# A change to a kernel

A Trainium2 kernel in raw Bass. Each change is traced through the code before it is run; then its result is given, and at the end why.

## The inputs

From the reference program:

~~~python
kernel_name = 'mk_decoder_postln_d1_seqx_r4_000eb5'
~~~

The reference program's inputs, by name, type and shape:

~~~text
x: float32 [1, 2048, 256]
ctx_1024: float32 [1, 1601, 256]
L0_attn_Wq: float32 [256, 512]
L0_attn_Wk: float32 [256, 512]
L0_attn_Wv: float32 [256, 512]
L0_attn_Wo: float32 [512, 256]
L0_attn_bo: float32 [256]
L0_xattn_Wq: float32 [256, 256]
L0_xattn_bq: float32 [256]
L0_xattn_Wk: float32 [256, 256]
L0_xattn_bk: float32 [256]
L0_xattn_Wv: float32 [256, 256]
L0_xattn_bv: float32 [256]
L0_xattn_Wo: float32 [256, 256]
L0_xattn_bo: float32 [256]
L0_ffn_gate_w: float32 [16, 256]
L0_ffn_w1: float32 [16, 128, 256]
L0_ffn_w3: float32 [16, 128, 256]
L0_ffn_w2: float32 [16, 256, 128]
L0_ffn_sw1: float32 [128, 256]
L0_ffn_sw3: float32 [128, 256]
L0_ffn_sw2: float32 [256, 128]
~~~

## The kernel

This version passes the check below. Parts that the changes do not touch are left out, as marked.

~~~python
from contextlib import ExitStack
import concourse.bass as bass
from concourse import mybir
F32 = mybir.dt.float32
BF16 = mybir.dt.bfloat16
F32R = mybir.dt.float32r
I32 = mybir.dt.int32
U32 = mybir.dt.uint32
ALU = mybir.AluOpType
ACT = mybir.ActivationFunctionType
X = mybir.AxisListType.X
XY = mybir.AxisListType.XY
P = 128
SEQ, DIM = 2048, 256
KEYS = 1601
TILES = SEQ // P
CHUNK = 512
CHUNKS = SEQ // CHUNK
TPC = CHUNK // P
DK = DIM // P
# ... lines 21 to 24 left out
C_HEADS, C_DH = 16, 16
C_SCALE = C_DH ** -0.5
GROUP = 4
GROUPS = C_HEADS // GROUP
# ... lines 29 to 31 left out
SPLIT = 3
LEVELS = 2
SROWS = SPLIT * C_DH
MROW = P // 2 - 1
Q_LEVEL = (0, 1, 0)
K_LEVEL = (0, 0, 1)
SIDES = 2
HALF = P // SIDES
PAIRS = GROUP // SIDES
MAIN = KEYS // CHUNK
REST = -(-(KEYS - MAIN * CHUNK) // 2) * 2
PIECES = MAIN + 1
UNITS = TPC * PAIRS * MAIN + PAIRS
PER_STEP = UNITS // KT
LEAD = KT + 2
# ... lines 47 to 53 stand in the diff
MOVE_NUM_AT = 3
INVERT_AT = 6
MOVE_DEN_AT = 7
DEN = CHUNK * GROUP // P
EXPERTS, HID, TOPK = 16, 128, 4
# ... lines 59 to 62 left out
BATCHES = 2
TOKEN_TILES = (GATE_FIRST, TILES - GATE_FIRST)
FIRST_TOKEN = (0, GATE_FIRST)
# ... lines 66 to 74 stand in the diff
STAGE_HALF = tuple(n // 2 for n in STAGE_TILES)
ROUND = float(2 ** 23)
BELOW = 12
# ... lines 78 to 94 left out
def buffer(G):
    return (G + 1) % GROUPS
assert max(SLOT_TILES) <= P and X_SLOTS % Y_SLOTS == 0
assert len(WORK) == TILES + ALL_SLOTS
assert LASTK > 0 and REST * TPC <= CHUNK and UNITS == PER_STEP * KT
def decoder_layer(nc, a, out):
    with ExitStack() as ctx:
# ... lines 102 to 105 left out
        kparts_d = nc.dram_tensor("kparts_d", (LEVELS, DIM, KEYS), F32).ap()
        qparts_d = nc.dram_tensor("qparts_d", (LEVELS, DIM, SEQ), F32).ap()
        sorted_d = [nc.dram_tensor(f"sorted_d{b}", (SLOT_TILES[b] * P, ROW), F32).ap() for b in range(BATCHES)]
        given_d = [nc.dram_tensor(f"given_d{b}", (TOKEN_TILES[0] * P * TOPK + X_SLOTS * P, DIM), F32).ap()
# ... lines 110 to 142 left out
        logits, probs, zero_gate, gate_work = (
            sb(name, [P, TILES, EXPERTS]) for name in ("logits", "probs", "zero_gate", "gate_work"))
# ... lines 145 to 149 left out
        before = sb("before", [P, P], F32R)
# ... lines 151 to 154 left out
        which = sb("which", [P, TILES, TOPK])
# ... lines 156 to 168 left out
        qf = r2(3584, DK * CHUNK)
        qpart = r2(4608, LEVELS * DK * CHUNK).bitcast(F32R).rearrange("p (k n) -> p k n", k=LEVELS)
# ... lines 171 to 178 left out
        kstack = sb("kstack", [P, C_HEADS // SIDES, KEYS], F32R)
# ... lines 180 to 196 left out
        num_c = sb("num_c", [P, DK, CHUNK])
        den_c = sb("den_c", [P, DK, CHUNK])
        x2T = sb("x2T", [P, DK, CHUNK])
# ... lines 200 to 207 left out
        one_hot = sb("one_hot", [P, STAGE_TILES[0], TOPK, EXPERTS])
        rank = sb("rank", [P, STAGE_TILES[0] + 1, EXPERTS])
# ... lines 210 to 214 left out
        def sems(*names):
            return [sem(n) for n in names]
        ld_xT = sems(*(f"ld_xT{n}" for n in range(CHUNKS)))
        ld_wk, ld_w, ld_x, ld_ctx, ld_bias, idle_ready = sems("ld_wk", "ld_w", "ld_x", "ld_ctx", "ld_bias", "idle_ready")
        (consts_ready, zeros_ready, x_biased, kT_ready, kmax_ready, k_exp, xk_ready, xk_copied, ekT_ready,
         ek_copied, ctx_ready, ctx_copied, fold_ready, fold_copied) = sems(
            "consts_ready", "zeros_ready", "x_biased", "kT_ready", "kmax_ready", "k_exp", "xk_ready",
            "xk_copied", "ekT_ready", "ek_copied", "ctx_ready", "ctx_copied", "fold_ready", "fold_copied")
# ... lines 223 to 229 stand in the diff
            "b_var", "b_rstd", "x1_ready", "x1T_ready", "x1T_copied", "qp_ready", "qf_copied", "q_split",
            "q_written")
        q_stacked = sems(*(f"q_stacked{g}" for g in range(GROUPS)))
        (max_scores, max_read, neg_ready, max_stacked, ring_full, ring_read,
         pv_done, num_copied, num_moved, den_in, attn_ready, den_ready, den_written, den_moved, last_attn_ready, max_written, co_ready, co_read, c_var,
         c_rstd, x2_ready) = sems(
            "max_scores", "max_read", "neg_ready", "max_stacked", "ring_full", "ring_read",
            "pv_done", "num_copied", "num_moved", "den_in", "attn_ready", "den_ready", "den_written", "den_moved", "last_attn_ready", "max_written", "co_ready", "co_read",
            "c_var", "c_rstd", "x2_ready")
        gate_centred, gate_exp, zero_ready, chosen_ready, slots_ready, owner_ready = sems(
            "gate_centred", "gate_exp", "zero_ready", "chosen_ready", "slots_ready", "owner_ready")
        cleared_rows, sorted_cleared, x1_biased = sems("cleared_rows", "sorted_cleared", "x1_biased")
        scattered = [sems(f"scattered{s}a", f"scattered{s}b") for s in range(STAGES)]
        ld_we = sems(*(f"ld_we{n}" for n in range(EXPERTS // 4)))
        ld_ws = sem("ld_ws")
        ld_in = sems(*(f"ld_in{n}" for n in range(X_SLOTS)))
        y_stored = sems(*(f"y_stored{n}" for n in range(Y_SLOTS)))
        ld_given = sems(*(f"ld_given{n}" for n in range(G_SLOTS)))
        x2T_ready, x2T_copied, logits_ready, logits_copied, rank_ready, rank_copied = sems(
            "x2T_ready", "x2T_copied", "logits_ready", "logits_copied", "rank_ready",
            "rank_copied")
        (xT_ready, xT_copied, h_ready, tanh_ready, silu_ready, act_ready, actT_ready, actT_copied,
         y_done, y_copied, shared_added, combined, d_var, d_rstd, out_ready, out_written) = sems(
# ... lines 253 to 259 left out
        STEPS = CHUNKS * GROUPS * KT
        CHUNK_STEPS = GROUPS * KT
        def units_until(step):
            return min(CHUNKS * GROUPS * UNITS, PER_STEP * (step + 1 + LEAD))
        EXTRA = {}
        PROJ_AT = (12, 15, 18, 21)
        for c in range(CHUNKS - 1):
# ... lines 267 to 278 stand in the diff
        STEP_SLOT = [0]
        for step in range(STEPS):
            STEP_SLOT.append(STEP_SLOT[-1] + GROUP + (step in EXTRA))
        def slot(s, j):
            return STEP_SLOT[s] + j
        LAST_GROUP = KT * (CHUNKS * GROUPS - 1)
        WIDE_FROM = STEP_SLOT[LAST_GROUP]
        WIDE_RING = tuple((WIDE_FROM + k) % 3 for k in range(3)) + (4, 5, 6, 7)
        assert units_until(LAST_GROUP - 3) == CHUNKS * GROUPS * UNITS
# ... lines 288 to 293 left out
        def extra_slot(what, arg):
            step = next(k for k, v in EXTRA.items() if v == (what, arg))
            return slot(step, GROUP)
        def unit_bank(u):
            if u < ONE_PAIR:
                return 6
            return (0 if u < UNITS else 4, 6)[u % 2]
# ... lines 301 to 304 left out
        def queries_at(i):
            c, f = divmod(i - QUERIES_AT, TPC)
            return [(c, f)] if 0 <= c < CHUNKS and f < DK else []
        def units_at(i):
            return [2 * (i - FIRST_UNIT_AT) + n for n in range(2)] if i >= FIRST_UNIT_AT else [None, None]
        LAST = {6: ("proj", 0), 8: ("proj", 1), 10: ("proj", 2), 12: ("proj", 3), 16: ("x2T", 0), 17: ("x2T", 1),
                20: ("logits", 0), 29: ("rank", 0)}
        IN_TURN = []
        for i in range(-AHEAD, len(WORK) + BEHIND):
            if i in LAST:
                IN_TURN.append(LAST[i])
            if i + AHEAD < len(WORK):
                IN_TURN.append(("tile", i + AHEAD))
        def turn_bank(what, k):
            return bank(4 + IN_TURN.index((what, k)) % 2)
        def shared_until(i):
            return sum(kind == "shared" for kind, _ in WORK[:i])
        def experts_until(i):
            return sum(kind == "expert" for kind, _ in WORK[:i])
# ... lines 324 to 332 stand in the diff
                          (14, ((4, 4), (5, 5), (6, 6), (8, 7), (10, 12), (11, 13), (12, 14))),
                          (15, ((1, 15), (4, 8), (5, 9), (8, 10), (9, 11)))):
            for kt, e in places:
# ... lines 336 to 340 left out
        def unit(u):
            G, v = divmod(u, UNITS)
            if v >= TPC * PAIRS * MAIN:
# ... lines 344 to 349 stand in the diff
                sp.dma_start(xT[:, :, n * CHUNK:(n + 1) * CHUNK],
                             a["xT"][:, n * CHUNK:(n + 1) * CHUNK].rearrange("(k p) n -> p k n", p=P)).then_inc(ld_xT[n], 16)
            sp.dma_start(ctxT, a["ctxT"].rearrange("(k p) n -> p k n", p=P)).then_inc(ld_ctx, 16)
# ... lines 353 to 358 left out
            for row, name in ((bo_row, "L0_attn_bo"), (bv_row, "L0_xattn_bv"), (boc_row, "L0_xattn_bo")):
                sp.dma_start(row[:, :], a[name].rearrange("(a n) -> a n", a=1).broadcast_to([P, DIM])).then_inc(ld_bias, 16)
# ... lines 361 to 366 left out
            sp.dma_start(zeros_d, zero_gate[:, :, :].rearrange("p t e -> p (t e)")).then_inc(zeros_written, 16)
            sp.wait_ge(ones_written, 16)
            sp.wait_ge(zeros_written, 16)
            sp.wait_ge(ctx_ready, 1)
            for side in range(SIDES):
                sp.dma_start(kstack[HALF * side + SROWS:HALF * side + MROW, :, :].bitcast(F32).rearrange("r h n -> r (h n)"),
                             zeros_d.rearrange("(o a) b -> o (a b)", o=1)[:, 0:KW].broadcast_to([MROW - SROWS, KW])
                             ).then_inc(k_cleared, 16)
                row = HALF * side + MROW
                sp.dma_start(kstack[row:row + 1, :, :].bitcast(F32).rearrange("o h n -> o (h n)"),
                             ones_d.rearrange("(o a) b -> o (a b)", o=1)[:, 0:KW]).then_inc(k_stacked, 16)
            for f in range(DK):
# ... lines 379 to 385 stand in the diff
                    sp.dma_start(qstack[HALF * side + SROWS:HALF * side + MROW, first:last, :, :].bitcast(F32)
                                 .rearrange("r b p n -> r (b p n)"),
# ... lines 388 to 403 stand in the diff
                for b in range(SPLIT):
                    for side in range(SIDES):
                        row = HALF * side + C_DH * b
                        sp.dma_start(
                            qstack[row:row + C_DH, buffer(G), :, :].bitcast(F32),
                            qparts_d[Q_LEVEL[b], g * GROUP * C_DH:(g + 1) * GROUP * C_DH, c * CHUNK:(c + 1) * CHUNK
                                     ].rearrange("(h s d) n -> s d h n", s=SIDES, d=C_DH)[side]
                        ).then_inc(q_stacked[g], 16)
            def stack_max(G):
                sp.wait_ge(neg_ready, G + 1)
                if G >= 2:
                    sp.wait_ge(max_stacked, 16 * SIDES * (G - 1))
                sp.dma_start(max_d[G % 2].rearrange("w (a q) -> a w q", q=VW), negT[:, G % 2, :]).then_inc(max_written, 16)
                sp.wait_ge(max_written, 16 * (G + 1))
                for side in range(SIDES):
                    row = HALF * side + MROW
                    sp.dma_start(
                        qstack[row:row + 1, buffer(G), :, :].bitcast(F32).rearrange("o p n -> o (p n)"),
                        max_d[G % 2].rearrange("(o s w) n -> o s (w n)", o=2, s=SIDES)[0:1, side]).then_inc(max_stacked, 16)
            def move_num(G):
                c, g = divmod(G, GROUPS)
                k, first = divmod(g * GROUP * C_DH, P)
# ... lines 426 to 430 left out
                sp.dma_start(den[:, G % 2, :], numT[C_DH:P:VW, :].rearrange("h (r n) -> h r n", n=DEN)
                             ).then_inc(den_in, 16)
                for h in range(GROUP):
                    sp.dma_start(num_c[first + C_DH * h:first + C_DH * (h + 1), k, :],
                                 numT[VW * h:VW * h + C_DH, :]).then_inc(num_moved, 16)
            def move_den(G):
                k, first = divmod(G % GROUPS * GROUP * C_DH, P)
# ... lines 438 to 442 left out
                sp.wait_ge(den_written, 16 * (G + 1))
                sp.dma_start(den_c[first:first + GROUP * C_DH, k, :],
# ... lines 445 to 457 stand in the diff
                    sp.dma_start(w_all[:, place:place + DK, n * HID:(n + 1) * HID],
                                 a[name][:, e, :].rearrange("(k p) n -> p k n", p=P)).then_inc(ld_we[e // 4], 16)
# ... lines 460 to 469 left out
            def load_tile(i):
                kind, v = WORK[i]
                if kind == "expert":
                    b = int(v >= FIRST_SLOT[1])
                    if v in FIRST_SLOT:
                        for stage in range(STAGES):
                            if STAGE_BATCH[stage] == b:
                                for half in range(2):
                                    sp.wait_ge(scattered[stage][half], 16 * TOPK * STAGE_HALF[stage])
# ... lines 479 to 486 left out
            def load_given(t):
# ... lines 488 to 490 left out
                at = (t - FIRST_TOKEN[b]) * P * TOPK
                sp.dma_start(given[:, t % G_SLOTS, :, :],
                             given_d[b][at:at + P * TOPK, :].rearrange("(p j) n -> p j n", j=TOPK)
# ... lines 494 to 499 left out
            for s in range(STEPS):
# ... lines 501 to 518 left out
                if s in LOADS_AT:
# ... lines 520 to 522 left out
                    else:
                        sp.wait_ge(pv_done, KT * (CHUNKS * GROUPS - 2))
# ... lines 525 to 543 left out
        def _(pool):
# ... lines 545 to 566 left out
            pool.wait_ge(zero_ready, 4 + STAGES)
# ... lines 568 to 574 left out
            pool.memset(region1[:, KW:KW + VALS].rearrange("p (n w) -> p n w", w=VW)[:, :, C_DH:VW], 1.0).then_inc(zeros_ready, 1)
# ... lines 576 to 582 left out
            def mark(stage, half, j):
                n = STAGE_HALF[stage]
                at = STAGE_FIRST[stage] + half * n
                first = at - FIRST_TOKEN[STAGE_BATCH[stage]]
                if j >= 1:
                    pool.wait_ge(scattered[stage][half], 16 * j * n)
                link(pool.iota(x_rows[:, at:at + n, DIM:DIM + 1].bitcast(I32).rearrange("p t o -> p (t o)"),
                               pattern=[[P * TOPK, n]], base=first * P * TOPK + j, channel_multiplier=TOPK))
                link(pool.tensor_copy(x_rows[:, at:at + n, DIM + 1], gates[:, at:at + n, j]))
            def scatter(stage, half, t, j):
                pool.indirect_dma_start(out=sorted_d[STAGE_BATCH[stage]][:, :],
                                        out_offset=bass.IndirectOffsetOnAxis(ap=slots[:, t, j:j + 1], axis=0),
                                        in_=x_rows[:, t, :], in_offset=None).then_inc(scattered[stage][half], 16)
            def sort_row(stage, j, t):
                half, first = divmod(t, STAGE_HALF[stage])
                if j == 0 and t == 0:
                    pool.wait_ge(x2_ready, STAGE_FIRST[stage] + STAGE_TILES[stage])
                    pool.wait_ge(slots_ready, stage + 1)
                if first == 0:
                    mark(stage, half, j)
                scatter(stage, half, STAGE_FIRST[stage] + t, j)
# ... lines 604 to 616 left out
            def add_value_bias(t):
                r = krows(t)
                pool.wait_ge(vc_copied, t + 1)
                pool.tensor_tensor(vals[0:r, :, t, :, 0:C_DH], vals[0:r, :, t, :, 0:C_DH],
                                   bv_row[0:r, :].rearrange("p (g h d) -> p g h d", g=GROUPS, h=GROUP),
                                   ALU.add).then_inc(vals_ready, 1)
            pool.wait_ge(zeros_ready, 2)
            for i in range(FRONT):
                t = i - 4
                if 0 <= t < TILES:
                    pool.wait_ge(b_rstd, t + 1)
# ... lines 628 to 638 stand in the diff
                    pool.tensor_tensor(x_sb[:, t, :], x_sb[:, t, :], boc_row[:, :], ALU.add).then_inc(x1_biased, 1)
                if 0 <= i - 3 < TILES:
                    inverse_deviation(b_var, b_rstd, i - 3, 1)
# ... lines 642 to 644 left out
            pool.wait_ge(qf_copied, 2 * DK * CHUNKS)
            pool.wait_ge(vc_copied, KT)
            link(pool.memset(x_in[:, :, :], 0.0))
            pool.iota(x_in[:, :, DIM:DIM + 1].bitcast(I32).rearrange("p t o -> p (t o)"), pattern=[[P, X_SLOTS]],
                      base=TOKEN_TILES[0] * P * TOPK, channel_multiplier=1).then_inc(cleared_rows, 2)
            def divide(c, k):
                pool.wait_ge(den_moved, 16 * (GROUPS * c + GROUPS // DK * (k + 1)))
                pool.wait_ge(num_moved, 16 * GROUP * (GROUPS * c + GROUPS // DK * (k + 1)))
                if c >= 1 and k == 0:
                    pool.wait_ge(ring_full, extra_slot("proj", (c - 1, TPC - 1)) + 1)
                pool.tensor_tensor(attnT[:, k, :], num_c[:, k, :], den_c[:, k, :], ALU.mult).then_inc(attn_ready, 1)
            def add_attention(c, t):
                at = TPC * c + t
                pool.wait_ge(ring_read, extra_slot("proj", (c, t)) + 1)
                pool.tensor_tensor(x_sb[:, at, :], proj[:, t, :], x_sb[:, at, :], ALU.add).then_inc(co_read, 1)
            def normalise(c):
                pool.wait_ge(c_rstd, c + 1)
                for t in range(TPC):
                    at = TPC * c + t
                    pool.tensor_scalar(x_sb[:, at, :], x_sb[:, at, :], meanvar[:, t, 0:1], rstd[:, t:t + 1],
                                       ALU.subtract, ALU.mult).then_inc(x2_ready, 1)
            for s in range(STEPS):
                c, at = divmod(s, CHUNK_STEPS)
# ... lines 668 to 687 left out
            for i in range(-AHEAD, len(WORK) + BEHIND):
                if i == 13:
                    inverse_deviation(c_var, c_rstd, CHUNKS - 1, TPC)
                if i in SCATTER_AT:
                    sort_row(STAGES - 1, *SCATTER_AT[i])
# ... lines 693 to 696 left out
            t, half = TILES - 1, TOPK // 2
            mine = given[:, t % G_SLOTS, :, :]
            pool.wait_ge(ld_given[t % G_SLOTS], 16 * (t // G_SLOTS + 1))
            link(pool.tensor_tensor(mine[:, 0:half, :], mine[:, 0:half, :], mine[:, half:TOPK, :], ALU.add))
# ... lines 701 to 707 left out
        def _(act):
# ... lines 709 to 720 left out
            def copy_keys(f):
                act.wait_ge(kc_ready, f + 1)
                act.activation(kf[:, f, :], psum[:, 4 * f * CHUNK:4 * f * CHUNK + KEYS], ACT.Identity,
                               bias=bk_c[:, f:f + 1]).then_inc(kc_copied, 1)
            def copy_values(t):
                r = krows(t)
                act.wait_ge(vc_ready, t + 1)
                act.activation(vals[0:r, :, t, :, 0:C_DH],
                               bank(vals_bank(t))[0:r, 0:DIM].rearrange("p (g h d) -> p g h d", g=GROUPS, h=GROUP),
# ... lines 730 to 742 stand in the diff
                if i == 0:
                    copy_values(0)
                for t in vals_at(i):
# ... lines 746 to 752 left out
                if 0 <= t < TILES:
                    act.wait_ge(x1T_ready, t + 1)
                    act.activation(xT[:, :, t * P:(t + 1) * P],
                                   bank(4)[:, 0:DK * P].rearrange("p (k n) -> p k n", k=DK),
                                   ACT.Copy).then_inc(x1T_copied, 1)
# ... lines 758 to 769 left out
            def copy_proj(c, t, n):
# ... lines 771 to 773 left out
                act.activation(proj[:, t, :], ring(n)[:, 0:DIM], ACT.Copy).then_inc(ring_read, 1)
            def copy_x2T(c, k, n):
                act.wait_ge(ring_full, n + 1)
                if c >= 1:
                    act.wait_ge(ring_full, extra_slot("logits", (c - 1, 1)) + 1)
                act.activation(x2T[:, k, :], ring(n), ACT.Copy).then_inc(ring_read, 1)
            def copy_logits(c, half, n):
                act.wait_ge(ring_full, n + 1)
                at = TPC * c + 2 * half
                act.activation(logits[:, at:at + 2, :].rearrange("p t e -> p (t e)"),
                               ring(n)[:, 0:2 * EXPERTS], ACT.Copy).then_inc(ring_read, 1)
            def copy_rank(stage, n):
# ... lines 786 to 789 left out
                act.activation(rank[:, 0:w, :].rearrange("p t e -> p (t e)"),
                               ring(n)[:, 0:w * EXPERTS], ACT.Copy).then_inc(ring_read, 1)
# ... lines 792 to 795 left out
            def last_x2T(k):
                act.wait_ge(x2T_ready, k + 1)
                act.activation(x2T[:, k, :], turn_bank("x2T", k), ACT.Copy).then_inc(x2T_copied, 1)
            def last_logits():
                act.wait_ge(logits_ready, 1)
                act.activation(logits[:, GATE_FIRST:TILES, :].rearrange("p t e -> p (t e)"),
                               turn_bank("logits", 0)[:, 0:TPC * EXPERTS], ACT.Copy).then_inc(logits_copied, 1)
            def last_rank():
                act.wait_ge(rank_ready, 1)
                act.wait_ge(slots_ready, STAGES - 1)
                act.activation(rank[:, 0:TPC + 1, :].rearrange("p t e -> p (t e)"),
                               turn_bank("rank", 0)[:, 0:(TPC + 1) * EXPERTS], ACT.Copy).then_inc(rank_copied, 1)
# ... lines 808 to 829 left out
                                   scale=x_in[:, v % X_SLOTS, DIM + 1:DIM + 2]).then_inc(y_copied, 1)
            for s in range(STEPS):
                G, kt = divmod(s, KT)
# ... lines 833 to 841 stand in the diff
                    if j == (2 if s >= LAST_GROUP else 1):
                        if kt == 1 and G >= 1:
                            copy_num(G - 1)
                    n = slot(s, j)
                    act.wait_ge(ring_full, n + 1)
                    act.activation(prob[0:rows_of, s % 3, j, :], ring(n)[0:rows_of], ACT.Exp).then_inc(ring_read, 1)
# ... lines 848 to 851 left out
                elif what == "x2T":
                    copy_x2T(*arg, n)
                elif what == "logits":
                    copy_logits(*arg, n)
                elif what == "rank":
# ... lines 857 to 859 left out
            copy_num(CHUNKS * GROUPS - 1)
            for i in range(-AHEAD, len(WORK) + BEHIND):
                what, k = LAST.get(i, (None, None))
                if what == "x2T":
                    last_x2T(k)
                elif what == "logits":
                    last_logits()
                elif what == "rank":
# ... lines 868 to 879 left out
        def _(pe):
# ... lines 881 to 937 left out
            def query(i):
                if i >= 2:
                    pe.wait_ge(q_centred, i - 1)
                for k in range(DK):
                    mm = pe.matmul(bank(i % 2), xT[:, k, i * P:(i + 1) * P], wq_s[:, k, :],
                                   start=(k == 0), stop=(k == DK - 1))
                mm.then_inc(q_ready, 1)
# ... lines 945 to 956 left out
            query(0)
# ... lines 958 to 960 left out
            def max_unit(u):
                G, p, qt, n = unit(u)
                g = G % GROUPS
                if u % UNITS == 0:
                    pe.wait_ge(q_stacked[g], 16 * SPLIT * SIDES * (G // GROUPS + 1))
                    pe.wait_ge(q_cleared, 16 * SIDES * (1 if G < GROUPS - 1 else 2))
                if u == 0:
                    pe.wait_ge(vc_copied, KT)
                    pe.wait_ge(k_stacked, 16 * (SPLIT + 1) * SIDES)
                    pe.wait_ge(k_cleared, 16 * SIDES)
                elif u < ONE_PAIR:
                    pe.wait_ge(max_read, u)
                else:
# ... lines 974 to 979 stand in the diff
                tiles = range(TPC) if qt is None else (qt,)
                w = REST if qt is None else CHUNK
                keys = slice(KEYS - REST, KEYS) if qt is None else slice(n * CHUNK, (n + 1) * CHUNK)
                for at, t in enumerate(tiles):
                    for side in range(SIDES):
                        rows_of = slice(HALF * side, HALF * side + MROW)
                        mm = pe.matmul(bank(unit_bank(u) + side)[:, at * w:(at + 1) * w],
                                       qstack[rows_of, buffer(G), p, t * P:(t + 1) * P],
                                       kstack[rows_of, g * PAIRS + p, keys], start=True, stop=True)
# ... lines 989 to 998 stand in the diff
                    if t == 0:
                        pe.wait_ge(vc_copied, 4)
# ... lines 1001 to 1007 left out
                if 0 <= t < TILES:
                    pe.wait_ge(x1_ready, t + 1)
                    if t == 0:
                        pe.wait_ge(kc_copied, 2)
                    else:
                        pe.wait_ge(x1T_copied, t)
                    for k in range(DK):
                        mm = pe.transpose(bank(4)[:, k * P:(k + 1) * P], x_sb[:, t, k * P:(k + 1) * P], ident[:, :])
                    mm.then_inc(x1T_ready, 1)
# ... lines 1017 to 1031 left out
                for c, f in queries_at(i):
                    pe.wait_ge(x1T_copied, TPC * (c + 1))
                    if c + f >= 1:
                        pe.wait_ge(qf_copied, 2 * (DK * c + f))
# ... lines 1036 to 1038 left out
                    mm.then_inc(qp_ready, 1)
            def ring_free(n):
                k = n - WIDE_FROM
                if k >= len(WIDE_RING):
                    pe.wait_ge(ring_read, n - len(WIDE_RING) + 1)
                elif k >= 3:
                    pe.wait_ge(max_read, CHUNKS * GROUPS * UNITS)
                elif n >= 3:
                    pe.wait_ge(ring_read, n - 2)
            def scores(s, j):
# ... lines 1049 to 1051 left out
                if kt == 0 and j == 0:
                    pe.wait_ge(max_stacked, 16 * SIDES * (G + 1))
                ring_free(n)
                p, side = divmod(j, SIDES)
# ... lines 1056 to 1058 left out
            def weigh(s, half):
# ... lines 1060 to 1062 left out
                if half == 0:
                    pe.wait_ge(ring_read, emptied(s, GROUP - 1))
# ... lines 1065 to 1071 left out
            def weigh_whole(s):
                G, kt = divmod(s, KT)
                g, r = G % GROUPS, krows(kt)
                pe.wait_ge(ring_read, emptied(s, GROUP - 1))
# ... lines 1076 to 1095 left out
            def gate_logits(c, half, n):
                pe.wait_ge(ring_read, extra_slot("x2T", (c, 1)) + 1)
# ... lines 1098 to 1106 left out
            def ranks(stage, to):
                n, at = STAGE_TILES[stage], STAGE_FIRST[stage] + stage
                pe.wait_ge(chosen_ready, (STAGE_FIRST[stage] + STAGE_TILES[stage]) // TPC)
                pe.wait_ge(zero_ready, 5 + STAGES)
# ... lines 1111 to 1228 left out
            pe.wait_ge(max_read, UNITS)
# ... lines 1230 to 1254 left out
            pe.wait_ge(max_read, CHUNKS * GROUPS * UNITS)
            for i in range(-AHEAD, len(WORK) + BEHIND):
# ... lines 1257 to 1265 left out
                elif what == "rank":
                    ranks(STAGES - 1, turn_bank("rank", 0)).then_inc(rank_ready, 1)
# ... lines 1268 to 1271 left out
                if i == 1:
                    pe.wait_ge(ring_read, slot(STEPS, 0))
                if 0 <= i - 1 < len(WORK):
                    turn_act(i - 1)
                if i == 2:
                    pe.wait_ge(num_copied, CHUNKS * GROUPS)
# ... lines 1278 to 1280 left out
        def _(dve):
# ... lines 1282 to 1294 left out
            for half in (0, S_DH):
                dve.tensor_copy(context[half:half + S_DH, :, half:half + S_DH],
                                bank(4)[half:half + S_DH, :].rearrange("p (f n) -> p f n", f=SF)
                                [:, :, half:half + S_DH]).then_inc(ctx_copied, 1)
# ... lines 1299 to 1303 left out
            def split_keys(f):
                dve.wait_ge(kc_copied, f + 1)
                link(dve.tensor_scalar(kpart[:, 0, f, :], kf[:, f, :], C_SCALE, None, ALU.mult))
                dve.scalar_tensor_tensor(out=kpart[:, 1, f, :], in0=kf[:, f, :], scalar=C_SCALE,
                                         in1=kpart[:, 0, f, :].bitcast(F32), op0=ALU.mult,
                                         op1=ALU.subtract).then_inc(k_split, 1)
# ... lines 1310 to 1330 left out
            for i in range(FRONT):
                first, second = units_at(i)
                if first is not None:
                    read_max(first)
                if i < TILES:
# ... lines 1336 to 1340 left out
                    dve.tensor_tensor(heads(qexp[:, i % 2, :]), heads(bank(i % 2)), spread(qmax[i % 2]),
                                      ALU.subtract).then_inc(q_centred, 1)
                t = i - 3
                if 0 <= t < TILES:
                    dve.wait_ge(y_ready, t + 1)
                    dve.wait_ge(x_biased, t + 1)
                    if t >= 2:
                        dve.wait_ge(x1_ready, t - 1)
# ... lines 1349 to 1351 left out
                    dve.tensor_scalar(var_eps[:, t % TPC:t % TPC + 1], meanvar[:, t % TPC, 1:2], EPS, None,
                                      ALU.add).then_inc(b_var, 1)
# ... lines 1354 to 1365 left out
            def finish_max(G):
                dve.wait_ge(max_read, UNITS * (G + 1))
# ... lines 1368 to 1375 left out
            def divide_last():
                k = DK - 1
                dve.wait_ge(den_moved, 16 * CHUNKS * GROUPS)
                dve.wait_ge(num_moved, 16 * GROUP * CHUNKS * GROUPS)
                dve.tensor_tensor(attnT[:, k, :], num_c[:, k, :], den_c[:, k, :], ALU.mult).then_inc(last_attn_ready, 1)
            def add_attention(c, t):
# ... lines 1382 to 1385 left out
                else:
                    dve.wait_ge(ring_read, extra_slot("proj", (c, t)) + 1)
# ... lines 1388 to 1393 left out
            def normalise(c, rsig, done):
                dve.wait_ge(rsig, c + 1)
                for t in range(TPC):
                    dve.tensor_scalar(x_sb[:, TPC * c + t, :], x_sb[:, TPC * c + t, :], meanvar[:, t, 0:1],
                                      rstd[:, t:t + 1], ALU.subtract, ALU.mult).then_inc(done, 1)
# ... lines 1399 to 1402 left out
            def gate_centre(c):
# ... lines 1404 to 1408 left out
                else:
                    dve.wait_ge(ring_read, extra_slot("logits", (c, 1)) + 1)
                link(dve.tensor_reduce(one, logits[:, lo:hi, :], X, ALU.max))
                dve.tensor_tensor(work, logits[:, lo:hi, :], wide(one, n), ALU.subtract).then_inc(gate_centred, 1)
# ... lines 1413 to 1428 left out
            def gate_share(c):
# ... lines 1430 to 1432 left out
                top = top8[:, lo:hi, 0:TOPK]
                link(dve.tensor_reduce(one, top, X, ALU.add))
                link(dve.reciprocal(one, one))
                link(dve.scalar_tensor_tensor(
                    out=gates[:, lo:hi, :], in0=top, scalar=0.5,
                    in1=one.rearrange("p (t o) -> p t o", o=1).broadcast_to([P, n, TOPK]), op0=ALU.mult, op1=ALU.mult))
            def gate_hot(c):
                lo, hi = TPC * c, TPC * (c + 1)
                at = lo - STAGE_FIRST[STAGE_OF[c]]
                hot = one_hot[:, at:at + TPC, :, :]
                if c == 0:
                    dve.wait_ge(zero_ready, 5 + STAGES)
                link(dve.tensor_copy(which[:, lo:hi, :], which8[:, lo:hi, 0:TOPK]))
                link(dve.tensor_tensor(
                    hot, which[:, lo:hi, :].rearrange("p t (j o) -> p t j o", o=1).broadcast_to([P, TPC, TOPK, EXPERTS]),
                    ramp[:, :].rearrange("p (a b e) -> p a b e", a=1, b=1).broadcast_to([P, TPC, TOPK, EXPERTS]),
                    ALU.is_equal))
            def gate_chosen(c):
                lo, hi = TPC * c, TPC * (c + 1)
                stage = STAGE_OF[c]
                at = lo - STAGE_FIRST[stage]
                hot = one_hot[:, at:at + TPC, :, :]
                link(dve.tensor_reduce(gate_work[:, lo:hi, :], hot.rearrange("p t j e -> p t e j"), X, ALU.add))
                dve.tensor_copy(chosen[:, lo + stage:hi + stage, :], gate_work[:, lo:hi, :]).then_inc(chosen_ready, 1)
            def by_token(ap, n):
# ... lines 1458 to 1464 stand in the diff
                rank_known(stage)
                n = STAGE_TILES[stage]
                link(dve.tensor_scalar(tiles_of[:, :], rank[:, n, :], (P - 1) / 2, 1.0 / P, ALU.add, ALU.mult))
                link(dve.tensor_scalar(tiles_of[:, :], tiles_of[:, :], ROUND, ROUND, ALU.add, ALU.subtract))
                link(dve.tensor_scalar(tiles_of[:, :], tiles_of[:, :], 1.0, None, ALU.max))
                link(dve.tensor_tensor_scan(ends[:, :], tiles_of[:, :], zero_gate[:, 0, :], 0.0, ALU.add, ALU.add))
                link(dve.tensor_tensor(start[:, :], ends[:, :], tiles_of[:, :], ALU.subtract))
                link(dve.tensor_scalar(start[:, :], start[:, :], float(P), None, ALU.mult))
                if stage == 0:
                    link(dve.tensor_copy(count[:, :], rank[:, n, :]))
                    link(dve.tensor_copy(reach[:, :], start[:, :]))
                    link(dve.tensor_scalar(room[:, 0, :], tiles_of[:, :], float(P), None, ALU.mult))
            def open_more(stage):
                rank_known(stage)
                n, k = STAGE_TILES[stage], stage - 1
                last_end = (ends[:, :] if k == 0 else more_ends[:, k - 1, :])[:, EXPERTS - 1:EXPERTS]
                link(dve.tensor_tensor(tiles_of[:, :], rank[:, n, :], count[:, :], ALU.add))
                link(dve.tensor_tensor(tiles_of[:, :], tiles_of[:, :], room[:, k, :], ALU.subtract))
                link(dve.tensor_scalar(tiles_of[:, :], tiles_of[:, :], 0.0, (P - 1) / 2, ALU.max, ALU.add))
                link(dve.tensor_scalar(tiles_of[:, :], tiles_of[:, :], 1.0 / P, None, ALU.mult))
                link(dve.tensor_scalar(tiles_of[:, :], tiles_of[:, :], ROUND, ROUND, ALU.add, ALU.subtract))
                link(dve.tensor_tensor_scan(more_ends[:, k, :], tiles_of[:, :], zero_gate[:, 0, :], 0.0, ALU.add, ALU.add))
                link(dve.tensor_scalar(more_ends[:, k, :], more_ends[:, k, :], last_end, None, ALU.add))
                link(dve.tensor_tensor(jump[:, k, :], more_ends[:, k, :], tiles_of[:, :], ALU.subtract))
                link(dve.tensor_scalar(jump[:, k, :], jump[:, k, :], float(P), None, ALU.mult))
                link(dve.tensor_tensor(jump[:, k, :], jump[:, k, :], room[:, k, :], ALU.subtract))
                link(dve.tensor_tensor(jump[:, k, :], jump[:, k, :], reach[:, :], ALU.subtract))
                if k + 1 < MORE:
                    link(dve.tensor_tensor(reach[:, :], reach[:, :], jump[:, k, :], ALU.add))
                    link(dve.tensor_scalar(tiles_of[:, :], tiles_of[:, :], float(P), None, ALU.mult))
                    link(dve.tensor_tensor(room[:, k + 1, :], room[:, k, :], tiles_of[:, :], ALU.add))
            def slot_of_choice(stage):
                n = STAGE_TILES[stage]
                r, hot, past, to = rank[:, 0:n, :], one_hot[:, 0:n, :, :], over[:, 0:n, :], over[:, n:2 * n, :]
                more = stage if STAGE_BATCH[stage] == 0 else 0
                if more:
                    link(dve.tensor_tensor(r, r, by_token(count[:, :], n), ALU.add))
                    link(dve.tensor_tensor(count[:, :], count[:, :], rank[:, n, :], ALU.add))
                link(dve.tensor_tensor(to, r, by_token(start[:, :], n), ALU.add))
                for k in range(more):
                    link(dve.tensor_tensor(past, r, by_token(room[:, k, :], n), ALU.is_ge))
                    link(dve.tensor_tensor(past, past, by_token(jump[:, k, :], n), ALU.mult))
                    link(dve.tensor_tensor(to, to, past, ALU.add))
                link(dve.tensor_tensor(
                    hot, hot, to.rearrange("p t (o e) -> p t o e", o=1).broadcast_to([P, n, TOPK, EXPERTS]), ALU.mult))
            def all_slots(stage):
                n, at = STAGE_TILES[stage], STAGE_FIRST[stage]
                link(dve.tensor_reduce(which[:, at:at + n, :], one_hot[:, 0:n, :, :], X, ALU.add))
                dve.tensor_copy(slots[:, at:at + n, :], which[:, at:at + n, :]).then_inc(slots_ready, 1)
# ... lines 1514 to 1519 left out
            def tile_owners(b):
                n = SLOT_TILES[b]
                first, other = who[:, 0, 0:n], who[:, 1, 0:n]
# ... lines 1523 to 1531 left out
                dve.tensor_tensor(owner_row[:, b, 0:n], first, other, ALU.add).then_inc(owner_ready, 1)
# ... lines 1533 to 1550 left out
            def combine(t):
                n = t % G_SLOTS
                half = TOPK // 2
# ... lines 1554 to 1566 left out
            def give_out(t):
                k = t % TPC
                dve.wait_ge(d_rstd, t + 1)
                dve.tensor_scalar(sums[:, t, :], sums[:, t, :], meanvar[:, k, 0:1], rstd[:, k:k + 1],
                                  ALU.subtract, ALU.mult).then_inc(out_ready, 1)
            for u in range(UNITS_IN_LOOP, units_until(-1)):
                read_max(u)
                if u == UNITS - 1:
                    finish_max(0)
            for s in range(STEPS):
                G, kt = divmod(s, KT)
                c, at = divmod(s, CHUNK_STEPS)
                for u in range(units_until(s - 1), units_until(s)):
                    read_max(u)
                    if u % UNITS == UNITS - 1:
                        finish_max(u // UNITS)
                if kt == INVERT_AT and G >= 1:
                    invert(G - 1)
                if 1 <= c < CHUNKS - 1:
# ... lines 1586 to 1598 left out
                    if at == 47:
                        gate_share(c - 1)
                    if at == 49:
# ... lines 1602 to 1614 stand in the diff
                        attended_stats(c - 1, at - 14)
                        if at == 13 + TPC:
                            add_eps(c_var)
# ... lines 1618 to 1625 left out
                        gate_which(c - 1)
                        gate_share(c - 1)
                    if at == 29:
# ... lines 1629 to 1643 stand in the diff
                what, k = LAST.get(i, (None, None))
                if what == "proj":
                    add_attention(CHUNKS - 1, k)
# ... lines 1647 to 1650 left out
                if i == 0:
                    invert(CHUNKS * GROUPS - 1)
# ... lines 1653 to 1673 left out
                if i == 31:
                    open_tiles(STAGES - 1)
                if i == 32:
                    slot_of_choice(STAGES - 1)
                if i == 33:
                    all_slots(STAGES - 1)
# ... lines 1680 to 1720 left out
~~~

## The check

Each version is built for the chip and then run in the instruction-level simulator with its race detector on. The run must end, and the outputs must be finite and agree with the reference within bounds. A version can fail by a data race, a semaphore race, a deadlock, NaN or inf, wrong values, a read of memory that it has not written, or a refusal by the build. The simulator fills memory that was never written with NaN and refuses most reads of bytes that still belong to an earlier tile. The race detector takes semaphore waits and drains, with what follows from them, as order. Queue order serves between TensorE's matmuls and transposes, except in the row-tile case below; on another engine it does not order a compute instruction's write after an earlier compute instruction's read, whatever the distance. It also counts as data races, when nothing orders them, two engines on one PSUM bank and 32-partition quadrant, reads included; two matmuls from different row tiles of one tiling mode into one bank and quadrant; and two Pool instructions in which different Q7 cores both read or both write the same 16 partitions, the cores being counted from each operand's start partition. A wait on an engine's compute instruction covers its earlier compute instructions. Most reads of SBUF or PSUM bytes last written under another tensor's name are refused, padding included.

## Change 1, to the kernel above

~~~diff
--- before.py
+++ after.py
@@ -47,7 +47,8 @@
 FRONT = TILES + 8
 TURN_Q, ATTEND, TURN_X = 1, 3, 5
 QUERIES_AT = 9
-FIRST_UNIT_AT = 14
+FIRST_UNIT_AT = 13
+STACKED_AT = (3, 6)
 UNITS_IN_LOOP = 2 * (FRONT - FIRST_UNIT_AT)
 ONE_PAIR = 6
 STACK_MAX_AT = 11
@@ -66,9 +67,9 @@
 SLOT_TILES = tuple((n * P * TOPK + EXPERTS * (P - 1)) // P for n in TOKEN_TILES)
 FIRST_SLOT = (0, SLOT_TILES[0])
 ALL_SLOTS = sum(SLOT_TILES)
-STAGES = CHUNKS
-STAGE_OF = (0, 1, 2, 3)
-STAGE_BATCH = (0, 0, 0, 1)
+STAGES = CHUNKS - 1
+STAGE_OF = (0, 0, 1, 2)
+STAGE_BATCH = (0, 0, 1)
 MORE = STAGE_BATCH.count(0) - 1
 STAGE_TILES = tuple(TPC * STAGE_OF.count(s) for s in range(STAGES))
 STAGE_FIRST = tuple(TPC * STAGE_OF.index(s) for s in range(STAGES))
@@ -223,7 +224,7 @@
         kc_ready, kc_copied, k_split, k_written, k_stacked, vc_ready, vc_copied, vals_ready, ones_written = sems(
             "kc_ready", "kc_copied", "k_split", "k_written", "k_stacked", "vc_ready", "vc_copied", "vals_ready",
             "ones_written")
-        zeros_written, k_cleared, q_cleared = sems("zeros_written", "k_cleared", "q_cleared")
+        zeros_written, k_cleared, q_cleared, k_rest = sems("zeros_written", "k_cleared", "q_cleared", "k_rest")
         (q_ready, q_centred, q_exp, qn_ready, qT_ready, qT_copied, y_ready, y_read, b_var, b_rstd,
          x1_ready, x1T_ready, x1T_copied, qp_ready, qf_copied, q_split, q_written) = sems(
             "q_ready", "q_centred", "q_exp", "qn_ready", "qT_ready", "qT_copied", "y_ready", "y_read",
@@ -267,12 +268,11 @@
             first = CHUNK_STEPS * (c + 1)
             if c == CHUNKS - 2:
                 jobs = ([(12 + t, "proj", t) for t in range(TPC)]
-                        + [(4, "rank", 1), (20, "x2T", 0), (21, "x2T", 1), (23, "logits", 0), (24, "logits", 1),
-                           (32, "rank", 2)])
+                        + [(4, "rank", 0), (20, "x2T", 0), (21, "x2T", 1), (23, "logits", 0), (24, "logits", 1),
+                           (32, "rank", 1)])
             else:
                 jobs = ([(PROJ_AT[t], "proj", t) for t in range(TPC)]
-                        + [(30, "x2T", 0), (32, "x2T", 1), (34, "logits", 0), (36, "logits", 1)]
-                        + ([(4, "rank", 0)] if c == CHUNKS - 3 else []))
+                        + [(30, "x2T", 0), (32, "x2T", 1), (34, "logits", 0), (36, "logits", 1)])
             for at, what, which_one in jobs:
                 assert first + at not in EXTRA
                 EXTRA[first + at] = (what, (c, which_one))
@@ -324,9 +324,9 @@
         COMBINE_AT = {84 + (9 * t) // 4: t for t in range(GATE_FIRST)}
         SCATTER_AT = {37 + 2 * k: divmod(k, TPC) for k in range(TOPK * TPC)}
         SORT_AT = {}
-        for stage, first, pace in ((0, 114, 2), (1, 166, 1.5), (2, 196, 0.75)):
-            for k in range(TOPK * TPC):
-                SORT_AT.setdefault(first + int(pace * k), []).append((stage, *divmod(k, TPC)))
+        for stage, first, pace in ((0, 166, 0.8), (1, 196, 0.75)):
+            for k in range(TOPK * STAGE_TILES[stage]):
+                SORT_AT.setdefault(first + int(pace * k), []).append((stage, *divmod(k, STAGE_TILES[stage])))
         assert sum(len(rows) for rows in SORT_AT.values()) == GATE_FIRST * TOPK and max(SORT_AT) < STEPS
         LOADS_AT = {}
         for G, places in ((13, ((4, 0), (5, 1), (10, 2), (11, 3))),
@@ -344,6 +344,13 @@
                 return G, v - TPC * PAIRS * MAIN, None, MAIN
             qt, rest = divmod(v, PAIRS * MAIN)
             return (G, rest // MAIN, qt, rest % MAIN)
+        def stack_keys(queue, f, side):
+            half = slice(C_HEADS // SIDES // DK * f, C_HEADS // SIDES // DK * (f + 1))
+            for b in range(SPLIT):
+                row = HALF * side + C_DH * b
+                queue.dma_start(kstack[row:row + C_DH, half, :].bitcast(F32),
+                                kparts_d[K_LEVEL[b], f * P:(f + 1) * P, :].rearrange("(h s d) n -> s d h n", s=SIDES, d=C_DH)[side]
+                                ).then_inc((k_stacked, k_rest)[f], 16)
         @block.sync
         def _(sp):
             for n in range(CHUNKS):
@@ -379,7 +386,8 @@
                 sp.wait_ge(k_split, f + 1)
                 for k in range(LEVELS):
                     sp.dma_start(kparts_d[k, f * P:(f + 1) * P, :], kpart[:, k, f].bitcast(F32)).then_inc(k_written, 16)
-            sp.wait_ge(k_written, 16 * LEVELS * DK)
+                sp.wait_ge(k_written, 16 * LEVELS * (f + 1))
+                stack_keys(sp, f, 0)
             def clear_queries(first, last):
                 n = (last - first) * PAIRS * CHUNK
                 for side in range(SIDES):
@@ -388,16 +396,10 @@
                                  zeros_d.rearrange("(o a) b -> o (a b)", o=1)[:, 0:n].broadcast_to([MROW - SROWS, n])
                                  ).then_inc(q_cleared, 16)
             clear_queries(1, GROUPS)
-            for b in range(SPLIT):
-                for side in range(SIDES):
-                    row = HALF * side + C_DH * b
-                    sp.dma_start(kstack[row:row + C_DH, :, :].bitcast(F32),
-                                 kparts_d[K_LEVEL[b]].rearrange("(h s d) n -> s d h n", s=SIDES, d=C_DH)[side]
-                                 ).then_inc(k_stacked, 16)
             def stack_queries(G):
                 c, g = divmod(G, GROUPS)
                 if G == GROUPS - 1:
-                    sp.wait_ge(q_written, 16 * CHUNKS)
+                    sp.wait_ge(q_written, 16 * DK * CHUNKS)
                     clear_queries(buffer(G), buffer(G) + 1)
                 if G >= 4:
                     sp.wait_ge(ring_full, emptied(KT * (G - 3) - 1, GROUP - 1))
@@ -445,13 +447,15 @@
                              den_d[G % 2].rearrange("h (o n) -> h o n", o=1).broadcast_to([GROUP, C_DH, CHUNK])
                              ).then_inc(den_moved, 16)
             for c in range(CHUNKS):
-                sp.wait_ge(q_split, c + 1)
-                sp.dma_start(qparts_d[:, :, c * CHUNK:(c + 1) * CHUNK].rearrange("k (f p) n -> p (k f) n", p=P),
-                             qpart.bitcast(F32).rearrange("p k (f n) -> p (k f) n", f=DK)).then_inc(q_written, 16)
-                if c == 0:
-                    sp.wait_ge(q_written, 16)
-                    for G in range(GROUPS - 1):
-                        stack_queries(G)
+                for f in range(DK):
+                    sp.wait_ge(q_split, DK * c + f + 1)
+                    sp.dma_start(qparts_d[:, f * P:(f + 1) * P, c * CHUNK:(c + 1) * CHUNK].rearrange("k p n -> p k n"),
+                                 qpart[:, :, f * CHUNK:(f + 1) * CHUNK].bitcast(F32)).then_inc(q_written, 16)
+                    if c == 0:
+                        sp.wait_ge(q_written, 16 * (f + 1))
+                        for G in range(GROUPS // DK * f, GROUPS // DK * (f + 1)):
+                            if G < GROUPS - 1:
+                                stack_queries(G)
             def load_expert(e):
                 place = W_PARTS * (e if e < BELOW else e + W_GAP)
                 for n, name in enumerate(("w1T", "w3T")):
@@ -628,11 +632,11 @@
                     pool.tensor_scalar(x_sb[:, t, :], resid[:, t % 2, :], meanvar[:, t % TPC, 0:1],
                                        rstd[:, t % TPC:t % TPC + 1], ALU.subtract, ALU.mult).then_inc(x1_ready, 1)
                 for c, f in queries_at(i - 1):
-                    if f == DK - 1:
-                        pool.wait_ge(qf_copied, 2 * DK * (c + 1))
-                        if c >= 1:
-                            pool.wait_ge(q_written, 16 * c)
-                        pool.tensor_tensor(qpart[:, 1, :], qf, qpart[:, 0, :].bitcast(F32), ALU.subtract).then_inc(q_split, 1)
+                    pool.wait_ge(qf_copied, 2 * (DK * c + f + 1))
+                    if c >= 1:
+                        pool.wait_ge(q_written, 16 * (DK * (c - 1) + f + 1))
+                    half = slice(f * CHUNK, (f + 1) * CHUNK)
+                    pool.tensor_tensor(qpart[:, 1, half], qf[:, half], qpart[:, 0, half].bitcast(F32), ALU.subtract).then_inc(q_split, 1)
                 t = i - TURN_X - 1
                 if 0 <= t < TILES:
                     pool.wait_ge(x1T_ready, t + 1)
@@ -730,13 +734,17 @@
                                ACT.Copy).then_inc(vc_copied, 1)
             copy_keys(0)
             for i in range(FRONT):
+                if i in STACKED_AT:
+                    f = STACKED_AT.index(i)
+                    act.wait_ge(k_written, 16 * LEVELS * (f + 1))
+                    stack_keys(act, f, 1)
                 for c, f in queries_at(i - 1):
                     act.wait_ge(qp_ready, DK * c + f + 1)
                     if c == 0:
                         act.wait_ge(k_written, 16 * LEVELS * DK)
-                    elif f == 0:
-                        act.wait_ge(q_split, c)
-                        act.wait_ge(q_written, 16 * c)
+                    else:
+                        act.wait_ge(q_split, DK * (c - 1) + f + 1)
+                        act.wait_ge(q_written, 16 * (DK * (c - 1) + f + 1))
                     half = slice(f * CHUNK, (f + 1) * CHUNK)
                     act.activation(qpart[:, 0, half], bank(5), ACT.Identity, bias=bq_c[:, f:f + 1]).then_inc(qf_copied, 1)
                     act.activation(qf[:, half], bank(5), ACT.Identity, bias=bq_c[:, f:f + 1]).then_inc(qf_copied, 1)
@@ -833,9 +841,9 @@
                 c, at = divmod(s, CHUNK_STEPS)
                 rows_of = krows(kt)
                 if s == 1:
-                    act.wait_ge(q_split, CHUNKS)
+                    act.wait_ge(q_split, DK * CHUNKS)
                 if s == 2:
-                    act.wait_ge(q_written, 16 * CHUNKS)
+                    act.wait_ge(q_written, 16 * DK * CHUNKS)
                 if s >= 3:
                     act.wait_ge(pv_done, s - 2)
                 for j in range(GROUP):
@@ -974,6 +982,8 @@
                     pe.wait_ge(max_read, u - 1)
                 if u == ONE_PAIR:
                     pe.wait_ge(q_centred, TILES)
+                if u == GROUPS // DK * UNITS:
+                    pe.wait_ge(k_rest, 16 * SPLIT * SIDES)
                 if u == UNITS:
                     pe.wait_ge(x1T_copied, TILES)
                     pe.wait_ge(qf_copied, 2 * DK * CHUNKS)
@@ -989,10 +999,10 @@
                 mm.then_inc(max_scores, 1)
             for i in range(FRONT):
                 first, second = units_at(i)
+                if 0 < i < TILES:
+                    query(i)
                 if first is not None:
                     max_unit(first)
-                if 0 < i < TILES:
-                    query(i)
                 t = i - ATTEND
                 if 0 <= t < TILES:
                     pe.wait_ge(qT_copied, t + 1)
@@ -1458,7 +1468,7 @@
                 return ap.rearrange("p (o e) -> p o e", o=1).broadcast_to([P, n, EXPERTS])
             def rank_known(stage):
                 if stage < STAGES - 1:
-                    dve.wait_ge(ring_read, extra_slot("rank", (CHUNKS - 3 + min(stage, 1), stage)) + 1)
+                    dve.wait_ge(ring_read, extra_slot("rank", (CHUNKS - 2, stage)) + 1)
                 else:
                     dve.wait_ge(rank_copied, 1)
             def open_tiles(stage):
@@ -1602,13 +1612,6 @@
                         gate_hot(c - 1)
                     if at == 51:
                         gate_chosen(c - 1)
-                if c == CHUNKS - 2:
-                    if at == 7:
-                        open_tiles(0)
-                    if at == 8:
-                        slot_of_choice(0)
-                    if at == 9:
-                        all_slots(0)
                 if c == CHUNKS - 1:
                     if 14 <= at < 14 + TPC:
                         add_attention(c - 1, at - 14)
@@ -1629,15 +1632,15 @@
                         gate_hot(c - 1)
                         gate_chosen(c - 1)
                     if at == 7:
+                        open_tiles(0)
+                    if at == 8:
+                        slot_of_choice(0)
+                    if at == 9:
+                        all_slots(0)
+                    if at == 37:
                         open_more(1)
-                    if at == 8:
                         slot_of_choice(1)
-                    if at == 9:
                         all_slots(1)
-                    if at == 37:
-                        open_more(2)
-                        slot_of_choice(2)
-                        all_slots(2)
                     if at == 42:
                         tile_owners(0)
             for i in range(-AHEAD, len(WORK) + BEHIND):
~~~

### Trace

1. The hunks, in order.
   - FIRST_UNIT_AT goes from 14 to 13, and STACKED_AT = (3, 6) is new.
   - STAGES goes from 4 to 3, with STAGE_OF (0,0,1,2) and STAGE_BATCH (0,0,1).
   - Semaphore `k_rest` is added.
   - The EXTRA rank jobs and SORT_AT are re-planned.
   - `stack_keys(queue, f, side)` writes one side's key rows in half f of kstack, counting on k_stacked for f=0 and k_rest for f=1.
   - SP calls it for side 0 per f, and the old full kstack loop is gone.
   - qpart is written to qparts_d per (c, f), so q_written and q_split now count DK per chunk.
   - Pool subtracts per half. ACT waits per half and issues `stack_keys` for side 1 at i=3 and i=6.
   - PE waits k_rest at u=52, and `query(i)` now precedes `max_unit(first)`.
   - DVE moves open_tiles, slot_of_choice and all_slots, and changes `rank_known`.

2. FIRST_UNIT_AT. FRONT = 24, so UNITS_IN_LOOP = 22. UNITS = 4*2*3+2 = 26, and with KT = 13, PER_STEP = 2 and LEAD = 15, `units_until(-1)` = 30. DVE reads on from 22 to 30, so the range is valid. Units 0 to 5 use banks 6 and 7. Unit 6 uses banks 0 and 1 and comes at i=16, after query(15), behind `pe.wait_ge(q_centred, TILES)`. DVE centres tile 15 at i=15, before its read_max(6) at i=16. Banks 0 and 1 are therefore handed over in order. At i=13 to 15 the query waits only q_centred i-1, from DVE trip i-2, so putting it first creates no cycle in the printed lines.

3. Key stacking shapes. `half` is slice(0,4) or slice(4,8) of 8, and 128 rows of kparts_d split as h=4, s=2, d=16, giving [16, 4, 1601] on both sides. Counts: k_stacked gets 2 ones rows plus 3*2 DMAs, which is 128, and PE waits 16*(3+1)*2 = 128. k_rest gets 6 DMAs, which is 96, and PE waits 96 at u = 2*26 = 52. Group 2 reads pair index g*PAIRS+p = 4 or 5, the second half, so the gate falls exactly where those bytes are first used. Scores of group 2 come after unit 52 on PE.

4. Can ACT's `wait_ge(k_written, 32)` be met by mixed increments? SP waits k_written 32 itself before it goes on to the f=1 pair, so only the two f=0 DMAs can fill the first 32. The 64 is a total. Both waits are exact. The placement of copy_keys(1) on ACT and of split_keys on DVE is in omitted lines; whether ACT at i=6 could precede copy_keys(1) is not shown.

5. Query writes for c=0. SP writes (0,0), waits q_written 16, then stacks G=0 and 1, which need rows 0 to 127, exactly f=0. It writes (0,1), waits 32, then stacks G=2 (rows 128 to 191). G=3 is held out by `G < GROUPS - 1` and later waits 16*8 = 128, the total. Shapes [P, 2, 512] agree on both sides.

6. Query writes for c≥1. Number them w = 2c+f. SP does `sp.wait_ge(q_split, w+1)` and issues write w, with no q_written wait for c≥1. Pool for w waits qf_copied 2(w+1), then `q_written, 16 * (DK*(c-1)+f+1)` = 16(w-1), then subtracts and increments q_split to w+1. ACT for w waits q_split w-1 and the same q_written 16(w-1).

7. By hand:
   - w=2 waits 16. SP waited 16 before it issued write 1, so that is exact.
   - w=3 waits 32. SP waited 32 before it issued write 2, so that is exact as well.
   - w=4, chunk 2 f=0, waits 48, meaning writes 0, 1 and 2 landed.

   What bounds write 3? It is issued once q_split is 4. That increment comes from Pool's w=3 subtraction, which waited only q_written 32. So write 3 may be issued while write 2 is still in flight. Pool's wait for 48 stands after its own q_split 4 in program order, and SP may already have issued write 3. The count is then 32 plus some of write 2's 16 increments plus some of write 3's 16.

8. Does queue order save this? Both DMAs are on SP. The Trainium skill's DMA page says a DMA's 16 increments come from engines that finish independently, that completion is not FIFO per issuing engine, and that two DMAs in flight sharing one semaphore let a wait for the earlier pass before it has landed. So 48 can be met by 8 of write 2 and 8 of write 3. Another wait might close it indirectly: ACT for w=4 waits q_split 3 and q_written 48, the same counter. PE's query projection waits x1T_copied 12 and qf_copied, neither coming from these writes. stack_queries is not called between them. Nothing printed requires write 2 alone to be complete.

9. What hangs on it. ACT's `act.activation(qpart[:, 0, half], ...)` for w=4 overwrites half 0 of level 0, which write 2 reads. Pool's subtraction overwrites level 1. The same happens for w=5 (wait 64 with writes 3 and 4 out), w=6 and w=7. Before the change, write c followed q_split c+1, whose Pool instruction had waited q_written 16*c, so at most one write was in flight and every count was exact. Splitting a write in two on one counter, with a reuse distance of two, lost that.

10. Stage planning. STAGE_TILES = (8,4,4), STAGE_HALF = (4,2,2), MORE = 1. rank for stage 0 has 9*16 = 144 columns, under 512. The rank job is at step 160, DVE open_tiles(0) at 163 and all_slots(0) at 165, and SORT_AT starts at 166 and runs to 190. Stage 1 has rank at 188, slots at 193, and sort from 196 to 207, below 208. gate_hot(1) fills one_hot 4 to 7 at step 153, and the gate_hot(2) overwrite of 0 to 3 comes well after all_slots(0) on DVE. open_more(1) has k=0, so `k + 1 < MORE` is false and jump needs one row. `mark` waits 16*j*n on its own semaphore, which is a complete total. This part closes.

11. one_hot grows 1 KiB per partition and rank 256 bytes. The total cannot be formed from the printed lines. The new ACT DMAs are plain HWDGE copies between DRAM and SBUF, which is legal there.

12. Weighing. The stage and key changes hold where visible. The q_written wait of 48 and its successors can be met by increments of different DMAs, independent of timing luck, as nothing orders write 3 after write 2. The detector should meet it as an ambiguous semaphore wait, with the qpart overwrite race as its consequence and second in rank. A hang from the position of copy_keys(1) is possible but unshown. The forecast is a semaphore race on q_written.

Verdict before the run: it fails with a semaphore race (chance of passing: 13 in 100).

### Result

The version failed with a semaphore race.

~~~text
SemaphoreRace: Activation (I-2090) waits for semaphore $153 q_written >= 48, which can be met by SP (I-123) (incremented it to 48) and also by SP (I-125) (incremented it to 64): on hardware the wait may pass after either.
~~~

## Trying a fix

Step 7 found it: Activation's I-2090 waits q_written >= 48 while SP's I-123 (to 48) and I-125 (to 64) are both outstanding. SP must hold each write until the earlier ones land; one wait there mends the Activation and Pool waits for every later half.

~~~diff
--- before.py
+++ after.py
@@ -450,4 +450,6 @@
                 for f in range(DK):
                     sp.wait_ge(q_split, DK * c + f + 1)
+                    if c >= 1:
+                        sp.wait_ge(q_written, 16 * (DK * c + f))
                     sp.dma_start(qparts_d[:, f * P:(f + 1) * P, c * CHUNK:(c + 1) * CHUNK].rearrange("k p n -> p k n"),
                                  qpart[:, :, f * CHUNK:(f + 1) * CHUNK].bitcast(F32)).then_inc(q_written, 16)
~~~

Write w now starts only after q_written has reached 16w, so every increment past 48, 64, 80 or 96 is ordered after the increments that such a wait counts. SP waits only for transfers it has already issued, so no cycle arises, and no semaphore or byte is added. The totals stay at 128. The main risk is a fault later in the run, in the re-planned rank and scatter stages, whose helpers are partly left out. Chance of passing: 84 in 100.

The patched version passed the check.

The run confirms that with SP's new wait the q_written counts are exact; the patched version was not run on a chip. The patch cures the fault but adds more order than needed. "SP must hold each write until the earlier ones land" is too strong: a semaphore for each half would do. It gives up the overlap of write 3, and of each write after it, with the write before; writes 1 and 2 were already held by the waits for chunk 0.

## Why change 1 failed

The rule is in the message, and the Trainium skill's DMA page says the same: a DMA's increments come from engines that finish independently, so two DMAs in flight on one semaphore can fill one wait. A chip could be harmed: ACT can overwrite `qpart` while a write still reads it. The original kernel also had one counter, but one write per chunk, each issued after Pool had waited `16 * c`.

The trace in hindsight. The forecast was right. Steps 6 to 8 decided it and hold. Step 2's KT = 13 rests on a left-out line, though ceil(1601/128) agrees with it. Step 4 left the place of copy_keys(1) on ACT open, and step 12 kept a hang as possible; the patched version keeps that code and its run ended, so the simulator settles the doubt there. The same pass meets the stage plan of step 10 and the space of step 11 unchanged.

To carry over. When one DMA per trip is split into several on the same semaphore, and a reuse wait names an earlier one than the last issued, check that each later DMA is issued either after that wait or after the DMAs that the wait counts have landed; otherwise the count can be met by the later one.
